# A change to a kernel

A Trainium2 kernel in raw Bass. Each change is traced through the code before it is run; then its result is given, and at the end why.

## The inputs

From the reference program:

~~~python
kernel_name = 'mk_flamingo_gated_d1_seqx_r8_0f966a'
~~~

The reference program's inputs, by name, type and shape:

~~~text
x: float32 [8, 256, 128]
ctx_1024: float32 [8, 64, 128]
g_xattn: float32 [1]
g_ffn: float32 [1]
L0_xattn_Wq: float32 [128, 128]
L0_xattn_Wkv: float32 [128, 256]
L0_xattn_Wout: float32 [128, 128]
L0_xattn_bout: float32 [128]
L0_ffn_Wg: float32 [128, 8]
L0_ffn_bg: float32 [8]
L0_ffn_W1: float32 [8, 128, 512]
L0_ffn_W2: float32 [8, 128, 512]
L0_ffn_W3: float32 [8, 512, 128]
~~~

## The kernel

This version passes the check below. Parts that the changes do not touch are left out, as marked.

~~~python
import concourse.bass as bass
from concourse import mybir
from contextlib import ExitStack
def flamingo_gated_block(nc, x, ctx, g_xattn, g_ffn, wq, wk, wv, wout, bout, wg, bg, w1, w2, w3,
                         slots_dram, answers_dram, out):
    fp32, bf16 = mybir.dt.float32, mybir.dt.bfloat16
    i32, u32 = mybir.dt.int32, mybir.dt.uint32
    ALU = mybir.AluOpType
    ACT = mybir.ActivationFunctionType
    AX = mybir.AxisListType
    B, N, D = x.shape
    M = ctx.shape[1]
    HEADS, HD = 16, 8
    PAIRS = HEADS // 2
    UP = 4
    UNITS = 2 * B
    KEYS = M + N
    T = B * N
    TILES = T // 128
    GROUPS = ((0, 1), (1, 1), (2, 2), (4, 2), (6, 2))
    GROUP_OF = [g for g, (_, n) in enumerate(GROUPS) for _ in range(n)]
    STORES = B // 2
    E, _, H = w1.shape
    HC = H // 128
    TOPK = 2
    CAP = int(T / E * 1.25)
    SLOTS = E * CAP
    ST_TILES = (CAP + 127) // 128
    LAST = CAP - 128 * (ST_TILES - 1)
    SCALE = float(HD) ** -0.5
    QROW = 6 * HD
    KROWS = QROW + 2
    QPART = (0, 0, 0, 1, 1, 2)
    KPART = (0, 1, 2, 0, 1, 0)
    VB = 18
    VBLKS = 3 * PAIRS * 2
    VW = 32
    ROW = D + 2
    NEVER = 1 << 22
    MASKED = -1e30
    CLEAR = 5
    EPS = 1e-5
    es = ExitStack()
    with es:
        def sb(name, shape, dt=fp32):
            return es.enter_context(nc.sbuf_tensor(name, shape, dt))
        def sem(name):
            return es.enter_context(nc.semaphore(name))
        PS = es.enter_context(nc.psum_tensor("PS", [128, 8, 512], fp32))
        xs = sb("xs", [128, TILES, D])
        kst = sb("kst", [128, B * PAIRS * KEYS], bf16)
        qst = sb("qst", [128, B * PAIRS * N], bf16)
        pt = sb("pt", [128, 2, 2 * UP, 512])
        vp = sb("vp", [128, B * VBLKS * VB + VW])
        kp = sb("kp", [128, 3, B, KEYS], bf16)
        qp = sb("qp", [128, 3, B, N], bf16)
        wqs = sb("wqs", [128, D])
        wks = sb("wks", [128, D])
        wvs = sb("wvs", [128, D])
        wos = sb("wos", [128, D])
        bb = sb("bb", [128, D])
        minus = sb("minus", [2, KEYS], bf16)
        wgs = sb("wgs", [128, E])
        bg2 = sb("bg2", [128, 2, E])
        gx = sb("gx", [128, 1])
        gf = sb("gf", [128, 1])
        tgx = sb("tgx", [128, 1])
        tgf = sb("tgf", [128, 1])
        ident = sb("ident", [128, 128])
        identb = sb("identb", [128, 128], bf16)
        halves = sb("halves", [128, 2, 128], bf16)
        maskb = sb("maskb", [128, 128], bf16)
        tri = sb("tri", [128, 128], bf16)
        ones = sb("ones", [128, 128], bf16)
        zeros = sb("zeros", [128, 256])
        half = sb("half", [128, 4])
        iotak = sb("iotak", [128, 4, E])
# ... lines 78 to 118 left out
        h2t = work[:, 5 * N:6 * N]
        def keys_of(r, g):
            b0, n = GROUPS[g]
            return kst[r, b0 * PAIRS * KEYS:(b0 + n) * PAIRS * KEYS].rearrange("p (g b k) -> p g b k", g=PAIRS, b=n)
        def queries_of(r, g):
            b0, n = GROUPS[g]
            return qst[r, b0 * PAIRS * N:(b0 + n) * PAIRS * N].rearrange("p (g b n) -> p g b n", g=PAIRS, b=n)
        kf = kst[:, :].bitcast(fp32)
        o = 0
        def room(n):
            nonlocal o
            o += n
            return kf[:, o - n:o]
# ... lines 132 to 140 left out
        def vblock(b, chunk, pair, par):
            v0 = ((b * 3 + chunk) * 2 * PAIRS + 2 * pair + par) * VB
            return vp[:, v0:v0 + VW]
        def vplaces(p0, p1, b, chunk, n):
            v = vp[p0:p1, (b * 3 + chunk) * 2 * PAIRS * VB:(b * 3 + chunk + n) * 2 * PAIRS * VB]
            return bass.AP(tensor=v.tensor, offset=v.offset,
                           ap=[v.ap[0], [2 * VB, n * PAIRS], [VB + HD + 1, 2], [1, HD]])
        def vones(p0, p1, b, chunk, par, n):
            v = vp[p0:p1, (b * 3 + chunk) * 2 * PAIRS * VB + par * VB + 9 * par + HD:
                   (b * 3 + chunk) * 2 * PAIRS * VB + par * VB + 9 * par + HD + 1]
            return bass.AP(tensor=v.tensor, offset=v.offset,
                           ap=[v.ap[0], [3 * 2 * PAIRS * VB, B - b], [2 * VB, n * PAIRS]])
        w_in = sem("w_in")
        x_in = [sem(f"x_in{g}") for g in range(len(GROUPS))]
        ctx_in = sem("ctx_in")
        small_in = sem("small_in")
        zeros_set = sem("zeros_set")
        vp_zeroed = sem("vp_zeroed")
        vp_set = sem("vp_set")
        fixed_in = sem("fixed_in")
        consts = sem("consts")
        cast = sem("cast")
        bias_scaled = sem("bias_scaled")
        bias_added = sem("bias_added")
        dram_zero = sem("dram_zero")
        stat = sem("stat")
        eps_added = sem("eps_added")
        rstd_ready = sem("rstd_ready")
        xn_ready = sem("xn_ready")
# ... lines 170 to 185 left out
        stack_in = [sem(f"stack_in{g}") for g in range(len(GROUPS))]
# ... lines 187 to 193 left out
        st_ready = sem("st_ready")
        exp_done = sem("exp_done")
# ... lines 196 to 225 left out
        gate_done = sem("gate_done")
        hid_done = sem("hid_done")
        yo_ready = sem("yo_ready")
        yr_done = sem("yr_done")
        added = sem("added")
        stored = sem("stored")
        S_ROUTE = 7
        S_WTS = 5
        S_STAT = 2 * TILES
        N_CONSTS = 16
        EVERY, BATCHES = range(UNITS), range(B)
        SL = 16
        AT_S1 = -2 * SL
        AT_MAX = -2 * SL + 2
        AT_SPLIT = -SL + 1
        AT_MT = -SL + 3
        AT_MROW = -SL + 4
        AT_S2 = 0
        AT_EXP = 1
        AT_SEL = (9, 17)
        AT_PV = tuple(SL + 5 + 2 * i for i in range(5))
        AT_OTS = SL + 15
        AT_OT = 2 * SL + 1
        AT_INV = 2 * SL + 3
        AT_NORM = 2 * SL + 4
        AT_ATTT = 2 * SL + 6
        AT_ATTC = 2 * SL + 8
        AT_PROJ = 2 * SL + 10
        AT_X1 = 2 * SL + 12
        AT_STAT = (2 * SL + 13, 2 * SL + 15)
        AT_RSTD = 2 * SL + 15
        AT_TOK = 3 * SL + 2
        AT_H2T = 3 * SL + 4
        AT_H2C = 3 * SL + 6
        AT_LG = 3 * SL + 8
        AT_TOP = 3 * SL + 9
        AT_E01 = 3 * SL + 12
        AT_POS = 3 * SL + 13
        AT_DEST = 3 * SL + 14
        AT_SENT = (4 * SL + 4, 4 * SL + 6, 4 * SL + 12, 4 * SL + 20)
        def due(tick, slot, at):
            n = SL * tick + slot - at
            return n // SL if n % SL == 0 else None
        def batch_due(tick, slot, at):
            U = due(tick, slot, at)
            return U // 2 if U in EVERY and U % 2 else None
        O = PS[:, 6, 0:N]
        MT = PS[0:4 * UP, 6, N:2 * N]
        OT = PS[:, 7, 0:N].rearrange("p (t j c) -> p t j c", t=2, j=UP)
        MISC = PS[:, 7, N:2 * N]
        LOGITS = PS[:, 7, 0:2 * E].rearrange("p (t e) -> p t e", e=E)
        POS = PS[:, 7, 2 * E:4 * E].rearrange("p (t e) -> p t e", e=E)
        PT_COLS = ((64, 320, 0), (320, 512, 64), (0, 64, 192))
        def place(U):
            b = U // 2
            return GROUP_OF[b], b - GROUPS[GROUP_OF[b]][0], UP * (U % 2)
        block = es.enter_context(nc.Block())
        def load_q(eng, g, par, r, landed):
            row = 64 * par + HD * r
            b0, n = GROUPS[g]
            eng.wait_ge((q1_done, q2_done, q3_done)[QPART[r]], b0 + n)
            eng.dma_start(queries_of(slice(row, row + HD), g).rearrange("p g b n -> p g (b n)"),
                          qp[64 * par:64 * par + 64, QPART[r], b0:b0 + n, :].rearrange("p b n -> p (b n)")
                          ).then_inc(landed, 16)
        def load_k(eng, g, par, r, landed):
            row = 64 * par + HD * r
            b0, n = GROUPS[g]
            eng.wait_ge((k1_done, k2_done, k3_done)[KPART[r]], b0 + n)
            eng.dma_start(keys_of(slice(row, row + HD), g).rearrange("p g b k -> p g (b k)"),
                          kp[64 * par:64 * par + 64, KPART[r], b0:b0 + n, :].rearrange("p b k -> p (b k)")
                          ).then_inc(landed, 16)
        def load_part(eng, load, parts_, g, part, landed):
            for r in range(6):
                if parts_[r] == part:
                    load(eng, g, 0, r, landed)
                    load(eng, g, 1, r, landed)
        def load_quarter(eng, g, quarter):
            load, parts_ = ((load_q, QPART), (load_k, KPART))[quarter // 2]
            for part in ((0,), (1, 2))[quarter % 2]:
                load_part(eng, load, parts_, g, part, stack_in[g])
        def stacked(eng, g):
            eng.wait_ge(stack_in[g], 16 * (24 if g else 16))
            if g == 0:
                eng.wait_ge(stack_pool, 16 * 8)
        @block.sync
        def _(sp):
            def load_tokens(g):
                b0, n = GROUPS[g]
                sp.dma_start(xs[:, 2 * b0:2 * (b0 + n), :], x_tiles(x)[:, 2 * b0:2 * (b0 + n), :]).then_inc(x_in[g], 16)
            load_tokens(0)
            for w, s in ((wq, wqs), (wk, wks)):
                sp.dma_start(s[:, :], w).then_inc(w_in, 16)
            load_tokens(1)
            load_tokens(3)
            load_tokens(4)
            for s, w in ((gx, g_xattn.partition_broadcast(128)), (gf, g_ffn.partition_broadcast(128)), (wgs, wg),
                         (bg2[:, 0, :], bg.partition_broadcast(128)), (bg2[:, 1, :], bg.partition_broadcast(128)),
                         (wos, wout), (bb, bout.partition_broadcast(128))):
                sp.dma_start(s[:, :], w).then_inc(small_in, 16)
            sp.wait_ge(consts, 4)
            mn = minus[:, :]
            for par in range(2):
                sp.dma_start(kst[64 * par + QROW:64 * par + KROWS, :].rearrange("p (a k) -> p a k", k=KEYS),
                             bass.AP(tensor=mn.tensor, offset=mn.offset, ap=[mn.ap[0], [0, B * PAIRS], [1, KEYS]])
                             ).then_inc(fixed_in, 16)
            def load_maxima(U):
                gp, i, g0 = place(U)
                sp.wait_ge(mrow_done, U + 1)
                for par in range(2):
                    row = 64 * par + QROW
                    sp.dma_start(queries_of(slice(row, row + 2), gp)[:, g0:g0 + UP, i, :],
                                 mrow[2 * UP * par:2 * UP * par + 2 * UP, U % 2, :]).then_inc(m_in[U % 2], 16)
            def load_expert(e):
                if e >= 2:
                    sp.wait_ge(h_ready, HC * (e - 1))
                sp.dma_start(w1s[:, e % 2, :], w1[e]).then_inc(wx_in[e % 2], 16)
                sp.dma_start(w2s[:, e % 2, :], w2[e]).then_inc(wx_in[e % 2], 16)
                if e >= 2:
                    sp.wait_ge(yo_ready, e - 1)
                sp.dma_start(w3s[:, e % 2, :, :], w3[e].rearrange("(c p) d -> p c d", p=128)
                             ).then_inc(w3_in[e % 2], 16)
            def store_tokens(g):
                sp.wait_ge(x1_done, 2 * g + 2)
                sp.dma_start(x_tiles(out)[:, 4 * g:4 * g + 4, :], xs[:, 4 * g:4 * g + 4, :]).then_inc(stored, 16)
            load_part(sp, load_q, QPART, 0, 0, stack_in[0])
            load_part(sp, load_k, KPART, 0, 0, stack_in[0])
            load_part(sp, load_q, QPART, 0, 2, stack_in[0])
            load_part(sp, load_k, KPART, 0, 2, stack_in[0])
            load_quarter(sp, 1, 0)
            load_quarter(sp, 1, 2)
            load_quarter(sp, 2, 0)
            for tick in range(-1, UNITS):
                if tick + 1 < UNITS:
                    load_maxima(tick + 1)
                if tick < 1:
                    load_quarter(sp, 2, tick + 2)
                elif tick < 9:
                    load_quarter(sp, 3 + (tick - 1) // 4, (tick - 1) % 4)
                if tick == 9:
                    for g in range(len(GROUPS)):
                        stacked(sp, g)
                    load_expert(0)
                    load_expert(1)
                if tick >= 7 and tick % 4 == 3:
                    store_tokens((tick - 7) // 4)
            store_tokens(STORES - 1)
            for i in range(2):
                sp.wait_ge(sent[i], 16 * 4 * B // 2)
            sp.wait_ge(st_ready, 2 * UP * UNITS)
            for e in range(E):
                r0 = e * CAP
                sp.dma_start(ex[:, e, 0:ST_TILES - 1, :],
                             slots_dram[r0:r0 + 128 * (ST_TILES - 1), :].rearrange("(s p) c -> p s c", p=128)
                             ).then_inc(ex_in[e], 16)
                sp.dma_start(ex[0:LAST, e, ST_TILES - 1, :],
                             slots_dram[r0 + 128 * (ST_TILES - 1):r0 + CAP, :]).then_inc(ex_in[e], 16)
            for e in range(2, E):
                load_expert(e)
            sp.wait_ge(stored, 16 * STORES)
            sp.wait_ge(added, 16 * ST_TILES * E)
        @block.gpsimd
        def _(pool):
            nc.gpsimd.memset(ident[:, :], 0.0).then_inc(consts, 1)
            pool.wait_ge(consts, 1)
            nc.gpsimd.affine_select(out=ident[:, :], in_=ident[:, :], compare_op=ALU.not_equal, fill=1.0, base=0,
                                    pattern=[[-1, 128]], channel_multiplier=1).then_inc(consts, 1)
            nc.gpsimd.memset(half[:, :], -0.5).then_inc(consts, 1)
            nc.gpsimd.memset(minus[:, :], -1.0).then_inc(consts, 1)
            def rstd_of(g):
                b0, n = GROUPS[g]
                t0, t1 = 2 * b0, 2 * (b0 + n)
                pool.wait_ge(stat, 2 * t1)
                nc.gpsimd.tensor_scalar(veps[:, t0:t1], mv[:, t0:t1, 1], 1.0, EPS, ALU.mult, ALU.add
                                        ).then_inc(eps_added, 1)
                pool.wait_ge(eps_added, g + 1)
                nc.gpsimd.tensor_tensor(rstd[:, t0:t1], veps[:, t0:t1], half[:, 0:t1 - t0], ALU.pow
                                        ).then_inc(rstd_ready, 1)
            def third_parts(b):
                pool.wait_ge(q2_done, b + 1)
                nc.gpsimd.tensor_tensor(qp[:, 2, b, :], rq[b % 3], qp[:, 1, b, :], ALU.subtract).then_inc(q3_done, 1)
                pool.wait_ge(k2_done, b + 1)
                nc.gpsimd.tensor_tensor(kp[:, 2, b, :], rk[b % 3], kp[:, 1, b, :], ALU.subtract).then_inc(k3_done, 1)
            rstd_of(0)
            nc.gpsimd.memset(maskb[:, :], 0.0).then_inc(consts, 1)
            nc.gpsimd.memset(ones[:, :], 1.0).then_inc(consts, 1)
            nc.gpsimd.memset(halves[:, :, :], 0.0).then_inc(consts, 1)
            nc.gpsimd.memset(blank[:, :, :], 0.0).then_inc(consts, 1)
            rstd_of(1)
            pool.wait_ge(consts, 8)
            for i, p0 in enumerate((0, 64)):
                if i:
                    pool.wait_ge(consts, 10)
                mv_, hv = maskb[p0:p0 + 64, :], halves[p0:p0 + 64, :, :]
                nc.gpsimd.affine_select(out=mv_, in_=mv_, compare_op=ALU.is_ge, fill=MASKED, base=0,
                                        pattern=[[-1, 128]], channel_multiplier=1).then_inc(consts, 1)
                nc.gpsimd.affine_select(out=hv, in_=hv, compare_op=ALU.not_equal, fill=1.0, base=0,
                                        pattern=[[64, 2], [-1, 128]], channel_multiplier=1).then_inc(consts, 1)
            pool.wait_ge(consts, 12)
            pool.wait_ge(vp_zeroed, 2)
            for par in range(2):
                nc.gpsimd.memset(vones(0, 128, 0, 0, par, 2), 1.0).then_inc(vp_set, 1)
            pool.wait_ge(vp_set, 2)
            for par in range(2):
                nc.gpsimd.memset(vones(64, 128, 0, 2, par, 1), 1.0).then_inc(vp_set, 1)
            pool.wait_ge(vp_set, 4)
            rstd_of(2)
            load_part(pool, load_q, QPART, 0, 1, stack_pool)
            rstd_of(3)
            load_part(pool, load_k, KPART, 0, 1, stack_pool)
            third_parts(0)
            rstd_of(4)
            for b in range(1, B):
                third_parts(b)
            nc.gpsimd.affine_select(out=tri[:, :], in_=ones[:, :], compare_op=ALU.is_ge, fill=0.0, base=0,
                                    pattern=[[1, 128]], channel_multiplier=-1).then_inc(consts, 1)
            nc.gpsimd.iota(iotak[:, :, :], pattern=[[0, 4], [1, E]], base=0, channel_multiplier=0,
                           allow_small_or_imprecise_dtypes=True).then_inc(consts, 1)
            nc.gpsimd.iota(rows[:, :, :, :, D:D + 1].rearrange("p b k t c -> p (b k t) c").bitcast(i32),
                           pattern=[[2 * 128, B], [0, TOPK], [128, 2], [0, 1]], base=0,
                           channel_multiplier=1).then_inc(consts, 1)
            nc.gpsimd.iota(blank[:, :, D:D + 1].bitcast(i32), pattern=[[0, CLEAR], [0, 1]], base=NEVER,
                           channel_multiplier=0).then_inc(consts, 1)
            pool.wait_ge(small_in, 16 * 7)
            pool.wait_ge(tanh_done, 1)
            nc.gpsimd.tensor_scalar(bb[:, :], bb[:, :], tgx[:, 0:1], None, ALU.mult).then_inc(bias_scaled, 1)
            def add_bias(b):
                if b == 0:
                    pool.wait_ge(bias_scaled, 1)
                    pool.wait_ge(xn_ready, B)
                bv = bb[:, :]
                xv = xs[:, 2 * b:2 * b + 2, :]
                nc.gpsimd.tensor_tensor(xv, xv, bass.AP(tensor=bv.tensor, offset=bv.offset,
                                                        ap=[bv.ap[0], [0, 2], [1, D]]), ALU.add
                                        ).then_inc(bias_added, 1)
            def clear_slots(n):
                if n == 0:
                    pool.wait_ge(consts, N_CONSTS)
                nc.gpsimd.dma_start(slots_dram.rearrange("(p n) c -> p n c", p=128)[:, CLEAR * n:CLEAR * n + CLEAR, :],
                                    blank[:, :, :]).then_inc(dram_zero, 16)
            def select(U, i):
                pool.wait_ge(exp_done, 2 * UP * U + UP * (i + 1))
                v = pt[:, U % 2, UP * i:UP * i + UP, :]
                last = v[:, :, 0:128].rearrange("p h (c q) -> p h c q", c=2)
                nc.gpsimd.affine_select(out=last, in_=last, compare_op=ALU.is_ge, fill=0.0, base=64,
                                        pattern=[[0, UP], [0, 2], [1, 64]], channel_multiplier=-1).then_inc(sel_done, 1)
                mid = v[:, :, 320:448]
                nc.gpsimd.affine_select(out=mid, in_=mid, compare_op=ALU.is_ge, fill=0.0, base=0,
                                        pattern=[[0, UP], [1, 128]], channel_multiplier=-1).then_inc(sel_done, 1)
            def norm_batch(b):
                pool.wait_ge(stat, S_STAT + 4 * (b + 1))
                nc.gpsimd.tensor_scalar(veps2[:, b % 2, :], mv2[:, b % 2, :, 1], 1.0, EPS, ALU.mult, ALU.add
                                        ).then_inc(eps_added, 1)
                pool.wait_ge(eps_added, len(GROUPS) + b + 1)
                nc.gpsimd.tensor_tensor(rstd2[:, b % 2, :], veps2[:, b % 2, :], half[:, 0:2], ALU.pow
                                        ).then_inc(rstd_ready, 1)
            def send_rows(b, n):
                k, t = n // 2, n % 2
                if n == 0:
                    if b == 0:
                        pool.wait_ge(dram_zero, 16 * (SLOTS // 128 // CLEAR))
                    pool.wait_ge(dest_ready, b + 1)
                    pool.wait_ge(row1_done, b + 1)
                nc.gpsimd.indirect_dma_start(
                    out=slots_dram, out_offset=bass.IndirectOffsetOnAxis(
                        ap=dest[:, b % 2, 2 * t + k:2 * t + k + 1], axis=0),
                    in_=rows[:, b, k, t, :], in_offset=None,
                    bounds_check=SLOTS - 1, oob_is_err=False).then_inc(sent[b % 2], 16)
# ... lines 493 to 507 left out
            for e in range(E):
                if e == 0:
                    pool.wait_ge(stored, 16 * STORES)
                else:
                    pool.wait_ge(added, 16 * ST_TILES * e)
                for s in range(ST_TILES):
                    pool.wait_ge(yr_done, ST_TILES * e + s + 1)
                    n = 128 if s < ST_TILES - 1 else LAST
                    nc.gpsimd.indirect_dma_start(
# ... lines 517 to 521 left out
        def _(act):
# ... lines 523 to 525 left out
            act.dma_start(xs[:, 4:8, :], x_tiles(x)[:, 4:8, :]).then_inc(x_in[2], 16)
            act.wait_ge(zeros_set, 1)
            v0 = B // 2 * VBLKS * VB
            nz = (B * VBLKS * VB + VW - v0) // 16
# ... lines 530 to 535 left out
            def tokens_turned(b):
                act.wait_ge(tr_ready, b + 1)
                nc.scalar.copy(hcat[:, b, M:KEYS], PS[:, b % 2, 0:N]).then_inc(hT_ready, 1)
            tokens_turned(0)
            tokens_turned(1)
            for b in range(B):
                act.wait_ge(q_ready, b + 1)
                nc.scalar.copy(qp[:, 0, b, :], PS[:, 2 + b % 2, 0:N]).then_inc(q1_done, 1)
                act.wait_ge(k_ready, b + 1)
                nc.scalar.copy(kp[:, 0, b, :], PS[:, 4 + b % 2, 0:KEYS]).then_inc(k1_done, 1)
                act.wait_ge(rq_done, b + 1)
                nc.scalar.copy(qp[:, 1, b, :], rq[b % 3]).then_inc(q2_done, 1)
# ... lines 548 to 561 left out
            nc.scalar.activation(tgf[:, :], gf[:, :], ACT.Tanh).then_inc(tanh_done, 1)
            load_quarter(act, 1, 1)
            load_quarter(act, 1, 3)
            def maxima_row(U):
                act.wait_ge(mT_ready, U + 1)
                if U >= 2:
                    act.wait_ge(m_in[U % 2], 32 * (U // 2))
                nc.scalar.copy(mrow[:, U % 2, :], MT).then_inc(mrow_done, 1)
            def exponentials(U, h):
                n = 2 * UP * U + h
                if h == 0 and U >= 2:
                    act.wait_ge(pv_done, U - 1)
                act.wait_ge(st_ready, n + 1)
                nc.scalar.activation(pt[:, U % 2, h, :], PS[:, 4 + h % 2, :], ACT.Exp, scale=SCALE
                                     ).then_inc(exp_done, 1)
            def values_out(V):
                act.wait_ge(pv_done, V + 1)
                if V == 0:
                    act.wait_ge(q3_done, B)
                    act.wait_ge(k3_done, B)
                if V >= 2:
                    act.wait_ge(oT_ready, V - 1)
                nc.scalar.copy(ots[:, V % 2, :], O).then_inc(ot_done, 1)
            def attention_out(b):
                act.wait_ge(attT_ready, b + 1)
                if b >= 1:
                    act.wait_ge(y_ready, b)
                nc.scalar.copy(attT, MISC).then_inc(attT_done, 1)
            def tokens_turned_again(b):
                act.wait_ge(h2T_ready, b + 1)
                nc.scalar.copy(h2t, MISC).then_inc(h2T_done, 1)
                nc.scalar.copy(rows[:, b, 1, :, 0:D], rows[:, b, 0, :, 0:D]).then_inc(row1_done, 1)
            for tick in range(-1, UNITS + 5):
                for slot in range(SL):
                    for h in range(2 * UP):
                        if (U := due(tick, slot, AT_EXP + 2 * h)) in EVERY:
                            exponentials(U, h)
                    if (U := due(tick, slot, AT_MROW)) in EVERY:
                        maxima_row(U)
                        if U == 0:
                            load_quarter(act, 2, 3)
                    if (U := due(tick, slot, AT_OTS)) in EVERY:
                        values_out(U)
                    if (b := batch_due(tick, slot, AT_ATTC)) in BATCHES:
                        attention_out(b)
# ... lines 607 to 611 left out
            def tokens_in(e):
                act.wait_ge(xT_ready, e + 1)
                if e >= 2:
                    act.wait_ge(h_ready, HC * (e - 1))
                nc.scalar.copy(xT[:, e % 2, :], PS[:, e % 2, 0:CAP]).then_inc(xT_done, 1)
# ... lines 617 to 627 left out
        def _(dve):
            nc.vector.memset(zeros[:, :], 0.0).then_inc(zeros_set, 1)
            nc.vector.memset(vp[:, 0:B // 2 * VBLKS * VB], 0.0).then_inc(vp_zeroed, 1)
            def stats_of(g):
                b0, n = GROUPS[g]
                t0, t1 = 2 * b0, 2 * (b0 + n)
                dve.wait_ge(x_in[g], 16)
                if g >= 1:
                    dve.wait_ge(stat, 2 * t0)
                for t in range(t0, t1):
                    nc.vector.bn_stats(stats[:, t - t0, :], xs[:, t, :]).then_inc(stat, 1)
                for t in range(t0, t1):
                    dve.wait_ge(stat, t0 + t + 1)
                    nc.vector.bn_aggr(mv[:, t, :], stats[:, t - t0, :]).then_inc(stat, 1)
            def norm_tokens(b):
                dve.wait_ge(rstd_ready, GROUP_OF[b] + 1)
                if b >= 2:
                    dve.wait_ge(tr_ready, b - 1)
                for i in range(2):
                    t = 2 * b + i
                    c = nc.vector.tensor_scalar(xn[b % 2][:, i, :], xs[:, t, :], mv[:, t, 0:1], rstd[:, t:t + 1],
                                                ALU.subtract, ALU.mult)
                c.then_inc(xn_ready, 1)
            def parts(b):
                dve.wait_ge(q1_done, b + 1)
                if b >= 3:
                    dve.wait_ge(q3_done, b - 2)
                nc.vector.tensor_tensor(rq[b % 3], PS[:, 2 + b % 2, 0:N], qp[:, 0, b, :], ALU.subtract
                                        ).then_inc(rq_done, 1)
                dve.wait_ge(k1_done, b + 1)
                if b >= 3:
                    dve.wait_ge(k3_done, b - 2)
                nc.vector.tensor_tensor(rk[b % 3], PS[:, 4 + b % 2, 0:KEYS], kp[:, 0, b, :], ALU.subtract
                                        ).then_inc(rk_done, 1)
# ... lines 662 to 675 left out
            def maxima(U, p):
                n = UP * U + p
                dve.wait_ge(s_ready, n + 1)
                a = 2 * (n % 2)
                nc.vector.tensor_reduce(mx[:, U % 2, 0, 2 * p:2 * p + 2], PS[:, a:a + 2, 0:192], axis=AX.X, op=ALU.max)
                nc.vector.tensor_reduce(mx[:, U % 2, 1, 2 * p:2 * p + 2], PS[:, a:a + 2, 192:512], axis=AX.X,
                                        op=ALU.max).then_inc(max_done, 1)
            def split_maxima(U, step):
                m = mx[:, U % 2, :, :].rearrange("p t (g q) -> p t q g", q=2)
                if step == 0:
                    dve.wait_ge(max_done, UP * (U + 1))
                    if U >= 2:
                        dve.wait_ge(mT_ready, U - 1)
                    nc.vector.tensor_copy(mxb[:, U % 2, :, :, 0, :], m).then_inc(split_done, 1)
                if step == 1:
                    dve.wait_ge(split_done, 2 * U + 1)
                    nc.vector.tensor_tensor(mxb[:, U % 2, :, :, 1, :], m, mxb[:, U % 2, :, :, 0, :], ALU.subtract
                                            ).then_inc(split_done, 1)
            def invert(V):
                dve.wait_ge(oT_ready, V + 1)
                nc.vector.reciprocal(rec[:, :, :, :], OT[:, :, :, HD:2 * HD + 2:HD + 1]).then_inc(rec_done, 1)
# ... lines 697 to 727 left out
            def tokens_out(b):
                dve.wait_ge(rstd_ready, len(GROUPS) + b + 1)
                for i in range(2):
                    c = nc.vector.tensor_scalar(rows[:, b, 0, i, 0:D], xs[:, 2 * b + i, :], mv2[:, b % 2, i, 0:1],
                                                rstd2[:, b % 2, i:i + 1], ALU.subtract, ALU.mult)
                c.then_inc(h2_ready, 1)
# ... lines 734 to 776 left out
            def destinations(b, step):
# ... lines 778 to 800 left out
                if step == 4:
# ... lines 802 to 804 left out
                    nc.vector.scalar_tensor_tensor(dest[:, b % 2, :], slotf[:, :], -1.0, over[:, :], ALU.add, ALU.add
                                                   ).then_inc(dest_ready, 1)
            dve.wait_ge(consts, N_CONSTS)
            for tick in range(-2, UNITS + 5):
                for slot in range(SL):
# ... lines 810 to 832 left out
            def gated(e, c):
                n = HC * e + c
                dve.wait_ge(gate_done, n + 1)
                nc.vector.tensor_tensor(hid[:, e % 2, c, :], PS[:, 4 + n % 2, 0:CAP], gate[:, n % 2, :],
                                        ALU.mult).then_inc(hid_done, 1)
            def weighted(e):
                dve.wait_ge(yo_ready, e + 1)
                if e >= 2:
                    dve.wait_ge(added, 16 * ST_TILES * (e - 1))
                for s in range(ST_TILES):
                    n = 128 if s < ST_TILES - 1 else LAST
                    nc.vector.tensor_scalar(yr[0:n, e % 2, s, :], PS[0:n, 6 + e % 2, 128 * s:128 * s + D],
                                            ex[0:n, e, s, D + 1:D + 2], tgf[0:n, 0:1], ALU.mult, ALU.mult
                                            ).then_inc(yr_done, 1)
# ... lines 847 to 853 left out
        def _(pe):
            def transpose(src, n, bank):
                for i in range(n):
                    c = nc.tensor.transpose(PS[:, bank, 128 * i:128 * i + 128], src[:, i, :], ident[:, :])
                return c
            def turn_tokens_in(b):
                pe.wait_ge(xn_ready, b + 1)
                if b >= 2:
                    pe.wait_ge(hT_ready, b - 1)
                transpose(xn[b % 2], 2, b % 2).then_inc(tr_ready, 1)
            pe.wait_ge(consts, 2)
            pe.wait_ge(ctx_in, 16)
            transpose(ctxs, 4, 7).then_inc(ctxT_ready, 1)
# ... lines 867 to 870 left out
            for b in range(B):
                pe.wait_ge(hT_ready, b + 1)
                if b >= 2:
                    pe.wait_ge(rq_done, b - 1)
                nc.tensor.matmul(PS[:, 2 + b % 2, 0:N], wqs[:, :], hcat[:, b, M:KEYS], start=True, stop=True
                                 ).then_inc(q_ready, 1)
                if b >= 2:
                    pe.wait_ge(rk_done, b - 1)
                nc.tensor.matmul(PS[:, 4 + b % 2, 0:KEYS], wks[:, :], hcat[:, b, :], start=True, stop=True
                                 ).then_inc(k_ready, 1)
                if b >= 2:
                    pe.wait_ge(v_done, b - 1)
                for i, k0 in enumerate((0, 128, 192)):
                    c = nc.tensor.matmul(PS[:, 6 + b % 2, 128 * i:128 * i + 128], hcat[:, b, k0:k0 + 128], wvs[:, :],
                                         start=True, stop=True)
                c.then_inc(v_ready, 1)
                if b + 2 < B:
                    turn_tokens_in(b + 2)
            def scores(U, p):
                gp, i, g0 = place(U)
                n = UP * U + p
                if p == 0 and U % 2 == 0 and i == 0:
                    stacked(pe, gp)
                if n >= 2:
                    pe.wait_ge(max_done, n - 1)
                a = 2 * (n % 2)
                heads = []
                for par in range(2):
                    heads.append((PS[:, a + par, :], slice(64 * par, 64 * par + QROW), slice(64 * par, 64 * par + 64)))
                for bank, r, _ in heads:
                    nc.tensor.matmul(bank[:, 0:192], queries_of(r, gp)[:, g0 + p, i, 0:128],
                                     keys_of(r, gp)[:, g0 + p, i, 0:192], start=True, stop=False)
                for bank, r, _ in heads:
                    nc.tensor.matmul(bank[:, 192:512], queries_of(r, gp)[:, g0 + p, i, 128:256],
                                     keys_of(r, gp)[:, g0 + p, i, :], start=False, stop=False)
                for bank, _, h in heads:
                    mk = maskb[h, :]
                    dst = bank[:, 64:192]
                    nc.tensor.matmul(bass.AP(tensor=dst.tensor, offset=dst.offset, ap=[dst.ap[0], [320, 2], [1, 128]]),
                                     halves[h, 0, :],
                                     bass.AP(tensor=mk.tensor, offset=mk.offset, ap=[mk.ap[0], [0, 2], [1, 128]]),
                                     start=False, stop=False)
                for bank, _, h in heads:
                    mk = maskb[h, 0:64]
                    dst = bank[:, 128:192]
                    c = nc.tensor.matmul(bass.AP(tensor=dst.tensor, offset=dst.offset,
                                                 ap=[dst.ap[0], [320, 2], [1, 64]]),
                                         halves[h, 1, :],
                                         bass.AP(tensor=mk.tensor, offset=mk.offset, ap=[mk.ap[0], [0, 2], [1, 64]]),
                                         start=False, stop=True)
                c.then_inc(s_ready, 1)
            def scores_t(U, p, par):
                gp, i, g0 = place(U)
                if U == 0 and p == 0 and par == 0:
                    pe.wait_ge(fixed_in, 16 * 2)
                if p == 0 and par == 0:
                    pe.wait_ge(m_in[U % 2], 32 * (U // 2 + 1))
                r = slice(64 * par, 64 * par + KROWS)
                q, k = queries_of(r, gp)[:, g0 + p, i, :], keys_of(r, gp)[:, g0 + p, i, :]
                n = 2 * (UP * U + p) + par
                if n >= 2:
                    pe.wait_ge(exp_done, n - 1)
                bank = PS[:, 4 + par, :]
                for k0, (c0, c1, q0) in zip((0, 128, 192), PT_COLS):
                    c = nc.tensor.matmul(bank[:, c0:c1], k[:, k0:k0 + 128], q[:, q0:N], start=True, stop=True)
                c.then_inc(st_ready, 1)
            def values(V, step):
                b, g0 = V // 2, UP * (V % 2)
                if step == 0:
                    pe.wait_ge(sel_done, 4 * (V + 1))
                    if V >= 1:
                        pe.wait_ge(ot_done, V)
                    pe.wait_ge(mrow_done, min(V + 3, UNITS))
                chunk = step // 2
                c0, c1, q0 = PT_COLS[chunk]
                for par in ((0,), (1,), (0,), (1,), (0, 1))[step]:
                    for j in range(UP):
                        c = nc.tensor.matmul(O[VW * j:VW * j + VW, q0:N], vblock(b, chunk, g0 + j, par),
                                             pt[:, V % 2, 2 * j + par, c0:c1],
                                             start=(chunk == 0 and par == 0), stop=(chunk == 2 and par == 1))
                if step == 4:
                    c.then_inc(pv_done, 1)
# ... lines 953 to 965 left out
            def turn_values(V):
                pe.wait_ge(ot_done, V + 1)
                if V >= 1:
                    pe.wait_ge(att_done, V)
                if V % 2 == 0 and V >= 2:
                    pe.wait_ge(x1_done, V // 2)
                if V % 2 and V >= 3:
                    pe.wait_ge(wts_done, S_WTS * ((V - 3) // 2) + 3)
                for t in range(2):
                    c = nc.tensor.transpose(PS[:, 7, 128 * t:128 * t + 128], ots[:, V % 2, 128 * t:128 * t + 128],
                                            ident[:, :])
                c.then_inc(oT_ready, 1)
            def turn_attention(b):
                pe.wait_ge(att_done, 2 * b + 2)
                for t in range(2):
                    c = nc.tensor.transpose(MISC[:, 128 * t:128 * t + 128], att[:, b % 2, t, :], ident[:, :])
                c.then_inc(attT_ready, 1)
            def project(b):
                pe.wait_ge(attT_done, b + 1)
                if b == 0:
                    pe.wait_ge(small_in, 16 * 7)
                for t in range(2):
                    c = nc.tensor.matmul(MISC[:, 128 * t:128 * t + 128], attT[:, 128 * t:128 * t + 128], wos[:, :],
                                         start=True, stop=True)
                c.then_inc(y_ready, 1)
            def turn_tokens(b):
                pe.wait_ge(h2_ready, b + 1)
                pe.wait_ge(att_done, min(2 * b + 3, UNITS))
                for t in range(2):
                    c = nc.tensor.transpose(MISC[:, 128 * t:128 * t + 128], rows[:, b, 0, t, 0:D], ident[:, :])
                c.then_inc(h2T_ready, 1)
            def logits(b):
                pe.wait_ge(h2T_done, b + 1)
                for t in range(2):
                    c = nc.tensor.matmul(LOGITS[:, t, :], h2t[:, 128 * t:128 * t + 128], wgs[:, :],
                                         start=True, stop=True)
                c.then_inc(lg_ready, 1)
            def positions(b):
                pe.wait_ge(lab_ready, b + 1)
                pe.wait_ge(route, S_ROUTE * b)
                cur, rn = lab[:, b % 2, :, :], run[:, b % 2, :]
                nc.tensor.matmul(POS[:, 0, :], tri[:, :], cur[:, 0, :], start=True, stop=False)
                nc.tensor.matmul(POS[:, 0, :], ones[:, :], rn, start=False, stop=True)
                nc.tensor.matmul(POS[:, 1, :], tri[:, :], cur[:, 1, :], start=True, stop=False)
                nc.tensor.matmul(POS[:, 1, :], ones[:, :], cur[:, 0, :], start=False, stop=False)
                nc.tensor.matmul(POS[:, 1, :], ones[:, :], rn, start=False, stop=True).then_inc(pos_ready, 1)
            pe.wait_ge(consts, N_CONSTS)
            pe.wait_ge(cast, 1)
            pe.wait_ge(rq_done, B)
            pe.wait_ge(rk_done, B)
            for tick in range(-2, UNITS + 5):
                for slot in range(SL):
                    for h in range(2 * UP):
                        if (U := due(tick, slot, AT_S2 + 2 * h)) in EVERY:
                            scores_t(U, h // 2, h % 2)
                    for p in range(UP):
                        if (U := due(tick, slot, AT_S1 + 4 * p)) in EVERY:
                            scores(U, p)
                    if (U := due(tick, slot, AT_MT)) in EVERY:
                        maxima_t(U)
                    for step in range(5):
                        if (V := due(tick, slot, AT_PV[step])) in EVERY:
                            values(V, step)
                    if (V := due(tick, slot, AT_OT)) in EVERY:
                        turn_values(V)
                    if (b := batch_due(tick, slot, AT_ATTT)) in BATCHES:
# ... lines 1032 to 1040 left out
            def turn(e):
                pe.wait_ge(ex_in[e], 32)
                if e >= 2:
                    pe.wait_ge(xT_done, e - 1)
                for s in range(ST_TILES):
                    n = 128 if s < ST_TILES - 1 else LAST
                    c = nc.tensor.transpose(PS[:, e % 2, 128 * s:128 * s + n], ex[0:n, e, s, 0:D], ident[0:n, 0:n])
                c.then_inc(xT_ready, 1)
            def up(e, c):
                if c == 0:
                    pe.wait_ge(wx_in[e % 2], 32 * (e // 2 + 1))
                    pe.wait_ge(xT_done, e + 1)
                n = HC * e + c
                if n >= 2:
                    pe.wait_ge(hid_done, n - 1)
                nc.tensor.matmul(PS[:, 2 + n % 2, 0:CAP], w1s[:, e % 2, 128 * c:128 * c + 128], xT[:, e % 2, :],
                                 start=True, stop=True)
                nc.tensor.matmul(PS[:, 4 + n % 2, 0:CAP], w2s[:, e % 2, 128 * c:128 * c + 128], xT[:, e % 2, :],
                                 start=True, stop=True).then_inc(h_ready, 1)
            def down(e):
                pe.wait_ge(w3_in[e % 2], 16 * (e // 2 + 1))
                pe.wait_ge(hid_done, HC * (e + 1))
                if e >= 2:
                    pe.wait_ge(yr_done, ST_TILES * (e - 1))
                for s in range(ST_TILES):
                    n = 128 if s < ST_TILES - 1 else LAST
                    for c in range(HC):
                        m = nc.tensor.matmul(PS[0:n, 6 + e % 2, 128 * s:128 * s + D],
                                             hid[:, e % 2, c, 128 * s:128 * s + n], w3s[:, e % 2, c, :],
                                             start=(c == 0), stop=(c == HC - 1))
                m.then_inc(yo_ready, 1)
# ... lines 1072 to 1081 left out
    return nc
def x_tiles(ap):
    return ap.rearrange("b (t p) d -> p (b t) d", p=128)
def kernel(x, ctx_1024, g_xattn, g_ffn, L0_xattn_Wq, L0_xattn_Wkv, L0_xattn_Wout, L0_xattn_bout,
# ... lines 1086 to 1090 left out
    def by_parity(w):
        return _np.asarray(w).reshape(128, 8, 2, 8).transpose(0, 2, 3, 1).reshape(128, 128)
# ... lines 1093 to 1098 left out
    for name, a in ins.items():
        a = _np.ascontiguousarray(a)
        arrays[f"in_{name}"] = a
        args[name] = nc.dram_tensor(f"in_{name}", a.shape, _mybir.dt.from_np(a.dtype), kind="ExternalInput").ap()
    fp32 = _mybir.dt.float32
    args["slots_dram"] = nc.dram_tensor("slots", (8 * 320, 130), fp32, kind="Internal").ap()
    args["answers_dram"] = nc.dram_tensor("answers", (2 * 2048, 128), fp32, kind="Internal").ap()
    args["out"] = nc.dram_tensor("out_0", (8, 256, 128), fp32, kind="ExternalOutput").ap()
# ... lines 1107 to 1110 left out
~~~

## The check

Each version is built for the chip and then run in the instruction-level simulator with its race detector on. The run must end, and the outputs must be finite and agree with the reference within bounds. A version can fail by a data race, a semaphore race, a deadlock, NaN or inf, wrong values, a read of memory that it has not written, or a refusal by the build. The simulator fills memory that was never written with NaN and refuses most reads of bytes that still belong to an earlier tile.

## Change 1, to the kernel above

~~~diff
--- before.py
+++ after.py
@@ -29,7 +29,7 @@
     LAST = CAP - 128 * (ST_TILES - 1)
     SCALE = float(HD) ** -0.5
     QROW = 6 * HD
-    KROWS = QROW + 2
+    KROWS = 64
     QPART = (0, 0, 0, 1, 1, 2)
     KPART = (0, 1, 2, 0, 1, 0)
     VB = 18
@@ -59,7 +59,7 @@
         wvs = sb("wvs", [128, D])
         wos = sb("wos", [128, D])
         bb = sb("bb", [128, D])
-        minus = sb("minus", [2, KEYS], bf16)
+        fill = sb("fill", [16, 4 * KEYS], bf16)
         wgs = sb("wgs", [128, E])
         bg2 = sb("bg2", [128, 2, E])
         gx = sb("gx", [128, 1])
@@ -232,7 +232,7 @@
         S_ROUTE = 7
         S_WTS = 5
         S_STAT = 2 * TILES
-        N_CONSTS = 16
+        N_CONSTS = 17
         EVERY, BATCHES = range(UNITS), range(B)
         SL = 16
         AT_S1 = -2 * SL
@@ -322,12 +322,29 @@
                          (bg2[:, 0, :], bg.partition_broadcast(128)), (bg2[:, 1, :], bg.partition_broadcast(128)),
                          (wos, wout), (bb, bout.partition_broadcast(128))):
                 sp.dma_start(s[:, :], w).then_inc(small_in, 16)
-            sp.wait_ge(consts, 4)
-            mn = minus[:, :]
-            for par in range(2):
-                sp.dma_start(kst[64 * par + QROW:64 * par + KROWS, :].rearrange("p (a k) -> p a k", k=KEYS),
-                             bass.AP(tensor=mn.tensor, offset=mn.offset, ap=[mn.ap[0], [0, B * PAIRS], [1, KEYS]])
-                             ).then_inc(fixed_in, 16)
+            sp.wait_ge(consts, 5)
+            for g0, g1 in ((0, 1), (1, len(GROUPS))):
+                b0, b1 = GROUPS[g0][0], sum(GROUPS[g1 - 1])
+                for par in range(2):
+                    rows_ = slice(64 * par + QROW, 64 * par + KROWS)
+                    fv = fill[:, :]
+                    sp.dma_start(kst[rows_, b0 * PAIRS * KEYS:b1 * PAIRS * KEYS].rearrange("p (a k) -> p a k", k=4 * KEYS),
+                                 bass.AP(tensor=fv.tensor, offset=fv.offset,
+                                         ap=[fv.ap[0], [0, (b1 - b0) * PAIRS // 4], [1, 4 * KEYS]])
+                                 ).then_inc(fixed_in, 16)
+                    zv = zeros[0:KROWS - QROW, :]
+                    sp.dma_start(qst[rows_, b0 * PAIRS * N:b1 * PAIRS * N].bitcast(fp32)
+                                 .rearrange("p (a k) -> p a k", k=256),
+                                 bass.AP(tensor=zv.tensor, offset=zv.offset,
+                                         ap=[zv.ap[0], [0, (b1 - b0) * PAIRS * N // 512], [1, 256]])
+                                 ).then_inc(fixed_in, 16)
+                if g0 == 0:
+                    load_part(sp, load_q, QPART, 0, 0, stack_in[0])
+                    load_part(sp, load_k, KPART, 0, 0, stack_in[0])
+                    load_part(sp, load_q, QPART, 0, 2, stack_in[0])
+                    load_part(sp, load_k, KPART, 0, 2, stack_in[0])
+                    load_quarter(sp, 1, 0)
+                    load_quarter(sp, 1, 2)
             def load_maxima(U):
                 gp, i, g0 = place(U)
                 sp.wait_ge(mrow_done, U + 1)
@@ -347,12 +364,6 @@
             def store_tokens(g):
                 sp.wait_ge(x1_done, 2 * g + 2)
                 sp.dma_start(x_tiles(out)[:, 4 * g:4 * g + 4, :], xs[:, 4 * g:4 * g + 4, :]).then_inc(stored, 16)
-            load_part(sp, load_q, QPART, 0, 0, stack_in[0])
-            load_part(sp, load_k, KPART, 0, 0, stack_in[0])
-            load_part(sp, load_q, QPART, 0, 2, stack_in[0])
-            load_part(sp, load_k, KPART, 0, 2, stack_in[0])
-            load_quarter(sp, 1, 0)
-            load_quarter(sp, 1, 2)
             load_quarter(sp, 2, 0)
             for tick in range(-1, UNITS):
                 if tick + 1 < UNITS:
@@ -371,7 +382,7 @@
             store_tokens(STORES - 1)
             for i in range(2):
                 sp.wait_ge(sent[i], 16 * 4 * B // 2)
-            sp.wait_ge(st_ready, 2 * UP * UNITS)
+            sp.wait_ge(st_ready, UP * UNITS)
             for e in range(E):
                 r0 = e * CAP
                 sp.dma_start(ex[:, e, 0:ST_TILES - 1, :],
@@ -390,7 +401,9 @@
             nc.gpsimd.affine_select(out=ident[:, :], in_=ident[:, :], compare_op=ALU.not_equal, fill=1.0, base=0,
                                     pattern=[[-1, 128]], channel_multiplier=1).then_inc(consts, 1)
             nc.gpsimd.memset(half[:, :], -0.5).then_inc(consts, 1)
-            nc.gpsimd.memset(minus[:, :], -1.0).then_inc(consts, 1)
+            nc.gpsimd.memset(fill[:, :], 0.0).then_inc(consts, 1)
+            pool.wait_ge(consts, 4)
+            nc.gpsimd.memset(fill[0:2, :], -1.0).then_inc(consts, 1)
             def rstd_of(g):
                 b0, n = GROUPS[g]
                 t0, t1 = 2 * b0, 2 * (b0 + n)
@@ -411,16 +424,16 @@
             nc.gpsimd.memset(halves[:, :, :], 0.0).then_inc(consts, 1)
             nc.gpsimd.memset(blank[:, :, :], 0.0).then_inc(consts, 1)
             rstd_of(1)
-            pool.wait_ge(consts, 8)
+            pool.wait_ge(consts, 9)
             for i, p0 in enumerate((0, 64)):
                 if i:
-                    pool.wait_ge(consts, 10)
+                    pool.wait_ge(consts, 11)
                 mv_, hv = maskb[p0:p0 + 64, :], halves[p0:p0 + 64, :, :]
                 nc.gpsimd.affine_select(out=mv_, in_=mv_, compare_op=ALU.is_ge, fill=MASKED, base=0,
                                         pattern=[[-1, 128]], channel_multiplier=1).then_inc(consts, 1)
                 nc.gpsimd.affine_select(out=hv, in_=hv, compare_op=ALU.not_equal, fill=1.0, base=0,
                                         pattern=[[64, 2], [-1, 128]], channel_multiplier=1).then_inc(consts, 1)
-            pool.wait_ge(consts, 12)
+            pool.wait_ge(consts, 13)
             pool.wait_ge(vp_zeroed, 2)
             for par in range(2):
                 nc.gpsimd.memset(vones(0, 128, 0, 0, par, 2), 1.0).then_inc(vp_set, 1)
@@ -571,7 +584,7 @@
                 n = 2 * UP * U + h
                 if h == 0 and U >= 2:
                     act.wait_ge(pv_done, U - 1)
-                act.wait_ge(st_ready, n + 1)
+                act.wait_ge(st_ready, n // 2 + 1)
                 nc.scalar.activation(pt[:, U % 2, h, :], PS[:, 4 + h % 2, :], ACT.Exp, scale=SCALE
                                      ).then_inc(exp_done, 1)
             def values_out(V):
@@ -594,7 +607,7 @@
             for tick in range(-1, UNITS + 5):
                 for slot in range(SL):
                     for h in range(2 * UP):
-                        if (U := due(tick, slot, AT_EXP + 2 * h)) in EVERY:
+                        if (U := due(tick, slot, AT_EXP + 4 * (h // 2) + h % 2)) in EVERY:
                             exponentials(U, h)
                     if (U := due(tick, slot, AT_MROW)) in EVERY:
                         maxima_row(U)
@@ -891,12 +904,14 @@
                 n = UP * U + p
                 if p == 0 and U % 2 == 0 and i == 0:
                     stacked(pe, gp)
+                    if gp < 2:
+                        pe.wait_ge(fixed_in, 16 * 4 * (gp + 1))
                 if n >= 2:
                     pe.wait_ge(max_done, n - 1)
                 a = 2 * (n % 2)
                 heads = []
                 for par in range(2):
-                    heads.append((PS[:, a + par, :], slice(64 * par, 64 * par + QROW), slice(64 * par, 64 * par + 64)))
+                    heads.append((PS[:, a + par, :], slice(64 * par, 64 * par + KROWS), slice(64 * par, 64 * par + 64)))
                 for bank, r, _ in heads:
                     nc.tensor.matmul(bank[:, 0:192], queries_of(r, gp)[:, g0 + p, i, 0:128],
                                      keys_of(r, gp)[:, g0 + p, i, 0:192], start=True, stop=False)
@@ -919,20 +934,18 @@
                                          bass.AP(tensor=mk.tensor, offset=mk.offset, ap=[mk.ap[0], [0, 2], [1, 64]]),
                                          start=False, stop=True)
                 c.then_inc(s_ready, 1)
-            def scores_t(U, p, par):
+            def scores_t(U, p):
                 gp, i, g0 = place(U)
-                if U == 0 and p == 0 and par == 0:
-                    pe.wait_ge(fixed_in, 16 * 2)
-                if p == 0 and par == 0:
+                if p == 0:
                     pe.wait_ge(m_in[U % 2], 32 * (U // 2 + 1))
-                r = slice(64 * par, 64 * par + KROWS)
-                q, k = queries_of(r, gp)[:, g0 + p, i, :], keys_of(r, gp)[:, g0 + p, i, :]
-                n = 2 * (UP * U + p) + par
-                if n >= 2:
-                    pe.wait_ge(exp_done, n - 1)
-                bank = PS[:, 4 + par, :]
+                n = UP * U + p
+                if n >= 1:
+                    pe.wait_ge(exp_done, 2 * n)
                 for k0, (c0, c1, q0) in zip((0, 128, 192), PT_COLS):
-                    c = nc.tensor.matmul(bank[:, c0:c1], k[:, k0:k0 + 128], q[:, q0:N], start=True, stop=True)
+                    for par in range(2):
+                        r = slice(64 * par, 64 * par + KROWS)
+                        c = nc.tensor.matmul(PS[:, 4 + par, c0:c1], keys_of(r, gp)[:, g0 + p, i, k0:k0 + 128],
+                                             queries_of(r, gp)[:, g0 + p, i, q0:N], start=True, stop=True)
                 c.then_inc(st_ready, 1)
             def values(V, step):
                 b, g0 = V // 2, UP * (V % 2)
@@ -1015,10 +1028,9 @@
             pe.wait_ge(rk_done, B)
             for tick in range(-2, UNITS + 5):
                 for slot in range(SL):
-                    for h in range(2 * UP):
-                        if (U := due(tick, slot, AT_S2 + 2 * h)) in EVERY:
-                            scores_t(U, h // 2, h % 2)
                     for p in range(UP):
+                        if (U := due(tick, slot, AT_S2 + 4 * p)) in EVERY:
+                            scores_t(U, p)
                         if (U := due(tick, slot, AT_S1 + 4 * p)) in EVERY:
                             scores(U, p)
                     if (U := due(tick, slot, AT_MT)) in EVERY:
~~~

### Trace

1. The hunks in order.
 - Constants: `KROWS` goes from 50 to 64. `minus` [2, KEYS] becomes `fill` [16, 4*KEYS] bf16. `N_CONSTS` goes from 16 to 17.
 - sync: waits `consts` 5. For groups (0,1) and (1,5) it issues four DMAs each on `fixed_in`: `fill` into kst rows 48..63 and 112..127, and `zeros` into the same rows of qst. The group 0 and group 1 loads move between the two sets. The final `st_ready` wait becomes UP*UNITS.
 - gpsimd: memsets `fill` to 0 and then rows 0:2 to -1. The `consts` waits 8/10/12 become 9/11/13.
 - scalar: `exponentials` waits `st_ready` n//2+1, with new exp slots.
 - tensor: `scores` waits `fixed_in` 64 or 128 and reads 64 rows. `scores_t` does both parities, waits `exp_done` 2n and increments `st_ready` once per pair.

2. `consts` count. The early increments are ident memset 1, ident select 2, half 3, fill 4, fill[0:2] 5. Four memsets (maskb, ones, halves, blank) give 9, the first select pair 11, the second 13, and tri, iotak, rows, blank give 17. `pool.wait_ge(consts, 4)` stands before the overwrite of rows 0:2, so those two memsets are ordered. All the counts agree with the new waits.

3. DMA shapes. With B=8, N=256 and CAP=320, T=2048. PT_COLS and `0:192`/`192:512` give KEYS=320, so M=64.
 - kst, first set: b0=0, b1=sum((0,1))=1, so 1*8*320=2560 columns = 2 x 1280. The source repeat is 8//4=2.
 - kst, second set: b1=sum((6,2))=8, so 7*8*320=17920 = 14 x 1280, and the repeat is 14.
 - qst, first set: 2048 bf16 = 1024 fp32 = 4 x 256, and 2048//512=4.
 - qst, second set: 14336 bf16 = 28 x 256, and the repeat is 28.
 - Row count is 16 on both sides. The zero-step repeats are on the source, and both sides of the qst copy are fp32. The shapes are legal. `fill` adds 1920 bytes per partition; the full sum cannot be formed from the printed lines.

4. Who orders the two sources before they are read? For `fill`, `sp.wait_ge(consts, 5)` follows the second memset, so that read is closed. For `zeros`, the writer is `nc.vector.memset(zeros[:, :], 0.0).then_inc(zeros_set, 1)`, the first vector instruction. The new reader is `zv = zeros[0:KROWS - QROW, :]` in a DMA issued from sync.

5. Following sync from its start: it issues token and weight loads, none of which waits, and then `sp.wait_ge(consts, 5)`. No `zeros_set` wait appears anywhere in the sync block, which is printed whole. Could consts 5 imply the vector memset? The five producers on gpsimd wait only on `consts` 1 and `consts` 4, and their first wait on vector work (`stat`, in `rstd_of(0)`) comes after increment 5. So no chain leads from the vector memset to the first `zeros` DMA. The scalar queue, by contrast, has `act.wait_ge(zeros_set, 1)`. The Trainium skill's architecture page says the engines run in parallel and synchronize only through semaphores. The write of `zeros` on partitions 0..15 and the DMA's read are therefore unordered.

6. Would the read meet unwritten bytes in simulated time? The vector memset is 256 elements at the start of its queue, about 0.3 to 0.5 us. The sync DMA stands behind five gpsimd instructions, one of them over 1280 elements. The bytes are very likely present by then, so NaN or an unwritten read is unlikely. The missing ordering remains for a race detector.

7. `fixed_in` in `scores`: `pe.wait_ge(fixed_in, 16 * 4 * (gp + 1))` asks for 64 at group 0. Eight DMAs feed that semaphore, 128 in total. Is the second set held back until the tensor engine has passed 64? Between the sets sync waits only on q and k part counts of at most 2 inside the loads. The tensor engine reaches `scores(0, 0)` after `rq_done` B, so all eight may be in flight. The skill's DMA page says completion is not FIFO per issuing engine and that two DMAs sharing a semaphore can fill each other's count. Thus 64 can be reached with increments from the second set. `stack_in[0]` counts other DMAs and does not close it. This is a second fault, a possible semaphore race. The wait for 128 is the full total and is sound.

8. Rows 48..49 of qst in `scores`: must they be zero then? `load_maxima(U)` waits `mrow_done` U+1, which follows the maxima of unit U and so its `scores`. For U=0, `scores` sees zeros; the maxima arrive afterwards. Unit 2 is batch 1, group 1, and its fill is behind 128. Each unit has its own g0:g0+4, i region. Given completed fills, the products with -1 are 0 and the values stay right.

9. `scores_t` and exp. For n=0 there is no wait; n=1 waits `exp_done` 2, so banks 4 and 5 are both drained; n=63 waits 126. ACT's h=0 and h=1 both wait `st_ready` 1; the last, index 127, waits 64. The final sync wait is UP*UNITS = 4*16 = 64, equal to the total. PE completes matmuls in program order, so the increment on the last parity 1 matmul covers parity 0. Each bank holds disjoint column groups that do not accumulate, so `start=True` three times loses no data.

10. Deadlock. Exp slots for h=0..7 are 1, 2, 5, 6, 9, 10, 13, 14; PE `scores_t` slots are 0, 4, 8, 12. `maxima_row` on slot 4 needs `maxima_t` on slot 3, before the next `scores_t`. `select` at 9 and 17 follows exps at 6 and 14. `values` step 4 on slot 13 comes before `values_out` on slot 15. No cycle shows. `maxima_t` is left out, so its body is not judged.

11. Weighing. The unordered read of `zeros` exists on every schedule and is met first, in the opening DMAs of sync. The ambiguous 64 on `fixed_in` comes later, at the first `scores`. The forecast is a data race on `zeros` between the vector memset and the sync DMA, with the semaphore race as the nearest alternative.

Verdict before the run: it fails with a data race (chance of passing: 4 in 100).

### Result

The version failed with a data race.

~~~text
RaceCondition: Single-core race (core 0)
READ(zeros) without proper synchronization with prior op WRITE(zeros) which is DVE instruction #1, but this READ is only synchronized with DVE instructions through #0. The current op is SDMA packets on HWDGE queue of SP (qSPDynamicHW) engines 0,1,2,3,4,5,6,7,8,9,10,11,12,13,14,15 (#14 on engine 0).
Prior Instruction I-1551 : DVE Memset out=[dt.float32@zeros_set:[[256, 128], [1, 256]]] mode=Const constant=0  update:S[zeros_set]++1
Current Instruction I-67 :  SP DMACopy out=[dt.float32@qst_set+393216:[[8192, 16], [256, 4], [1, 256]]] in=[dt.float32@zeros_set:[[256, 16], [0, 4], [1, 256]]] queue=qSPDynamicHW mode=Copy oob_is_err=True cce_op=AluOpType.bypass single_packet=False ant_dge_precooked=False  update:S[fixed_in]+=16
~~~

## Trying a fix

Steps 4 and 5 found it: the message's DVE instruction #1 is the memset of `zeros`; the SP copy into `qst`, synchronized through #0 only, lacks a wait on `zeros_set`. Step 7's second fault, the shared `fixed_in`, needs one semaphore per set.

~~~diff
--- before.py
+++ after.py
@@ -158,5 +158,5 @@
         vp_zeroed = sem("vp_zeroed")
         vp_set = sem("vp_set")
-        fixed_in = sem("fixed_in")
+        fixed_in = [sem(f"fixed_in{i}") for i in range(2)]
         consts = sem("consts")
         cast = sem("cast")
@@ -324,4 +324,5 @@
                 sp.dma_start(s[:, :], w).then_inc(small_in, 16)
             sp.wait_ge(consts, 5)
+            sp.wait_ge(zeros_set, 1)
             for g0, g1 in ((0, 1), (1, len(GROUPS))):
                 b0, b1 = GROUPS[g0][0], sum(GROUPS[g1 - 1])
@@ -332,5 +333,5 @@
                                  bass.AP(tensor=fv.tensor, offset=fv.offset,
                                          ap=[fv.ap[0], [0, (b1 - b0) * PAIRS // 4], [1, 4 * KEYS]])
-                                 ).then_inc(fixed_in, 16)
+                                 ).then_inc(fixed_in[g0], 16)
                     zv = zeros[0:KROWS - QROW, :]
                     sp.dma_start(qst[rows_, b0 * PAIRS * N:b1 * PAIRS * N].bitcast(fp32)
@@ -338,5 +339,5 @@
                                  bass.AP(tensor=zv.tensor, offset=zv.offset,
                                          ap=[zv.ap[0], [0, (b1 - b0) * PAIRS * N // 512], [1, 256]])
-                                 ).then_inc(fixed_in, 16)
+                                 ).then_inc(fixed_in[g0], 16)
                 if g0 == 0:
                     load_part(sp, load_q, QPART, 0, 0, stack_in[0])
@@ -906,5 +907,5 @@
                     stacked(pe, gp)
                     if gp < 2:
-                        pe.wait_ge(fixed_in, 16 * 4 * (gp + 1))
+                        pe.wait_ge(fixed_in[gp], 16 * 4)
                 if n >= 2:
                     pe.wait_ge(max_done, n - 1)
~~~

The wait on `zeros_set` orders the memset before all four copies out of `zeros`; the vector engine sets it with its first instruction, so no cycle arises. Each `fixed_in` semaphore receives exactly four increments of 16, and its wait asks for all 64, so the other set cannot fill the count. One more semaphore is used. The remaining risk is a left-out line that uses `fixed_in` or rows 50 to 63 of `qst`; a pass is likely. Chance of passing: 86 in 100.

The patched version passed the check.

The run confirms that the patched version has no reported race and right values in the simulator; it was not run on a chip. The `zeros_set` wait cures the reported fault at one place that covers all four copies from `zeros`, and every part of the change stays. The split of `fixed_in` mends step 7's concern, but no run tested that hunk alone, so its need rests on the rule for counted waits and not on a run.

## Why change 1 failed

The deciding rule is on the Trainium skill's architecture page: engines synchronize only through semaphores, and unsynced access is a real hazard. Before the change, sync did not read `zeros`; its source was `minus`, which `consts` 4 covered, while the scalar queue had `act.wait_ge(zeros_set, 1)`. A chip is exposed too: a late memset would put stale bytes in rows that `scores` now multiplies. Step 6 estimates that this is unlikely, and no run on a chip tested it.

The trace in hindsight. Steps 4 and 5 decided it. One detail of step 6 is wrong: two of the five gpsimd instructions cover 1280 elements per partition, the memset of `fill` and the memset of `fill[0:2, :]`, not one. That only strengthens its estimate, and the result agrees with its conclusion, since the checker reported missing order and not unwritten bytes. The failing run stopped before it could settle step 7. By rule, an uncounted increment is safe when ordered after the wait or after the counted increments; those of the second set are ordered after neither, so the wait for 64 was open to them.

To carry over. When a change makes another engine or queue read an existing buffer, look for a wait on that buffer's own writer, direct or through a chain of waits; a count whose producers are on another engine than the writer and have no such wait before them, such as `consts` 5 here, orders nothing about it.
